# A change to a kernel

A Trainium2 kernel in raw Bass. Each change is traced through the code before it is run; then its result is given, and at the end why.

## The inputs

From the reference program:

~~~python
kernel_name = 'mk_flamingo_gated_d2_seqx_r4_b09ec0'
~~~

The reference program's inputs, by name, type and shape:

~~~text
x: float32 [32, 256, 256]
ctx_1024: float32 [32, 120, 256]
mask_BxS2_bf1: bool [32, 120]
g_xattn: float32 [2]
g_ffn: float32 [2]
L0_xattn_g_x: float32 [256]
L0_xattn_b_x: float32 [256]
L0_xattn_g_l: float32 [256]
L0_xattn_b_l: float32 [256]
L0_xattn_w_q: float32 [256, 512]
L0_xattn_w_kv: float32 [256, 1024]
L0_xattn_w_out: float32 [512, 256]
L0_xattn_g_o: float32 [256]
L0_xattn_b_o: float32 [256]
L0_ffn_Wr: float32 [256, 8]
L0_ffn_br: float32 [8]
L0_ffn_W1: float32 [8, 256, 1024]
L0_ffn_b1: float32 [8, 1024]
L0_ffn_W2: float32 [8, 1024, 256]
L0_ffn_b2: float32 [8, 256]
L1_xattn_Wq: float32 [256, 256]
L1_xattn_bq: float32 [256]
L1_xattn_Wk: float32 [256, 256]
L1_xattn_bk: float32 [256]
L1_xattn_Wv: float32 [256, 256]
L1_xattn_bv: float32 [256]
L1_xattn_Wo: float32 [256, 256]
L1_xattn_bo: float32 [256]
L1_ffn_Wr: float32 [256, 8]
L1_ffn_router_bias: float32 [8]
L1_ffn_Wg: float32 [4, 256, 128]
L1_ffn_Wu: float32 [4, 256, 128]
L1_ffn_Wd: float32 [4, 128, 256]
L1_ffn_conv_w: float32 [4, 1, 256]
L1_ffn_conv_b: float32 [256]
~~~

## The kernel

This version passes the check below. Parts that the changes do not touch are left out, as marked.

~~~python
from contextlib import ExitStack
import numpy as np
import concourse.bass as bass
from concourse import mybir
F32 = mybir.dt.float32
F32R = mybir.dt.float32r
BF16 = mybir.dt.bfloat16
U8 = mybir.dt.uint8
U16 = mybir.dt.uint16
U32 = mybir.dt.uint32
ALU = mybir.AluOpType
ACT = mybir.ActivationFunctionType
AX = mybir.AxisListType
B, S, D = 32, 256, 256
C = 120
P = 128
KD = D // P
QT = S // P
H0, DH = 8, 64
INNER = H0 * DH
KI = INNER // P
NKV = C + S
# ... lines 23 to 33 left out
def at_least(eng, sem, value):
    if not (isinstance(value, int) and value <= 0):
        eng.wait_ge(sem, value)
def by_itself(eng, waited):
    eng.sem_inc(waited, 1)
def batches(eng, step, tail=1):
# ... lines 40 to 49 left out
        last = nc.tensor.matmul(out, stationary(a, t), moving(b, t),
                                start=start and n == 0, stop=stop and n == len(todo) - 1)
# ... lines 52 to 64 left out
def routing(nc, t, keep, ctx):
    def sb(name, shape, dt=F32):
        return ctx.enter_context(nc.sbuf_tensor("r_" + name, shape, dt))
    def sem(name):
        return ctx.enter_context(nc.semaphore("r_" + name))
# ... lines 70 to 110 left out
    small_in, att_lo, mv1_ok, var1_ok, rs1_ok, y1_ok, xb_ok, x1_ok, stats2_ok, mv2_ok, var2_ok, rs2_ok, x2h_ok = (
        sem(s) for s in ("small_in", "att_lo", "mv1_ok", "var1_ok", "rs1_ok", "y1_ok", "xb_ok", "x1_ok", "stats2_ok",
# ... lines 113 to 120 left out
    def rsqrt(eng, b, mean_var, mean_var_ok, n, v, v_ok, r, r_ok, scales, minus_mean=None, shift=None):
# ... lines 122 to 125 left out
        for lo, hi, rows, mul, add in scales:
            nc.gpsimd.tensor_scalar(v[0:rows, lo:hi], mean_var[0:rows, lo:hi, 1], mul, add,
                                    ALU.mult, ALU.add).then_inc(v_ok, 1)
            if shift is not None:
                nc.gpsimd.tensor_scalar(minus_mean[0:rows, lo:hi], mean_var[0:rows, lo:hi, 0], -1.0, 0.0,
# ... lines 131 to 158 left out
    def router_in(eng, b):
        eng.wait_ge(rT_ok, b + 1)
        at_least(eng, logit_ok, b)
        nc.scalar.activation(rT[:], values[:].rearrange("p (k s) -> p k s", k=KD), ACT.Copy) \
# ... lines 163 to 250 left out
             nc.vector.tensor_copy(keep["row"][:, bass.ds(b, 1)].rearrange("p o n -> p (o n)"),
                                   slot[:].rearrange("p t k -> p (t k)")))
        assert step == N_ROUTE
    def router_turn(eng, b, p):
# ... lines 255 to 257 left out
        else:
            eng.wait_ge(att_lo, KI * (b + 1) + 2)
# ... lines 260 to 273 left out
    def router_count(eng, b):
        eng.wait_ge(soft, N_SOFT * (b + 1))
        if not (isinstance(b, int) and b == B - 1):
            eng.wait_ge(att_lo, KI * (b + 2))
# ... lines 278 to 282 left out
    keep["routing"] = {
        "ident": ident, "values": values, "tri": tri, "iota_e": iota_e, "slot0": slot0, "br": br, "wr": wr,
        "tgate": tgate, "minus_half": minus_half, "y1": y1, "xb": xb, "x1": x1, "mv1": mv1,
        "small_in": small_in, "att_lo": att_lo, "mv1_ok": mv1_ok, "y1_ok": y1_ok, "xb_ok": xb_ok, "x1_ok": x1_ok,
# ... lines 287 to 293 left out
def attend(nc, t, keep):
    ctx = ExitStack()
    with ctx:
        def sb(name, shape, dt=F32):
            return ctx.enter_context(nc.sbuf_tensor(name, shape, dt))
        def pb(name, shape):
            return ctx.enter_context(nc.psum_tensor(name, shape, F32))
# ... lines 301 to 307 left out
        small_in, att_lo, mv1_ok, y1_ok, xb_ok, x1_ok, x1_out, soft, route, x2h_ok, logit_ok = (r[n] for n in (
            "small_in", "att_lo", "mv1_ok", "y1_ok", "xb_ok", "x1_ok", "x1_out", "soft", "route", "x2h_ok", "logit_ok"))
        sent = keep["sent"]
        store, rsqrt, norm1, norm2, dispatch = (r[n] for n in ("store", "rsqrt", "norm1", "norm2", "dispatch"))
        x1_standardise, router_in, router_exp = (r[n] for n in ("x1_standardise", "router_in", "router_exp"))
        out_norm, x1_stat, logits_in, logits_shift, choose, counts_in, place = (r[n] for n in (
            "out_norm", "x1_stat", "logits_in", "logits_shift", "choose", "counts_in", "place"))
        router_turn, router_logits, router_count = (r[n] for n in ("router_turn", "router_logits", "router_count"))
        stage_kv = keep["w1_in"]
        wq = sb("a_wq", [P, 2, KD, INNER], F32R)
        wkv = sb("a_wkv", [P, 2, KD, 2 * INNER], F32R)
        wo = sb("a_wo", [P, 2, KI, D], F32R)
        mask_u8 = sb("a_mask_u8", [P, B, C], U8)
        mask_row = sb("a_mask_row", [P, 2, NKV])
        aff = sb("a_aff", [P, 4, KD])
        go = sb("a_go", [P, D])
        bo = sb("a_bo", [P, D])
        gate = sb("a_gate", [P, 4])
        xn = sb("a_xn", [P, 2, QT, D])
        cn = sb("a_cn", [P, 2, D])
        xr = sb("a_xr", [P, 2, QT, D])
        stats = sb("a_stats", [P, 3, 6])
        mv = sb("a_mv", [P, 3, 2])
        var = sb("a_var", [P, 3])
        nm = sb("a_nm", [P, 3])
        rs = sb("a_rs", [P, 3])
        sh = sb("a_sh", [P, 3])
        xh = sb("a_xh", [P, 3, D])
        kvin = sb("a_kvin", [P, KD, NKV])
        kvin2 = sb("a_kvin2", [P, 2, 2, KD, NKV], F32R)
        qT = sb("a_qT", [P, 2, KI, S])
        kT = sb("a_kT", [P, 2, KI, NKV])
        vo = sb("a_vo", [P, 2, 3, KI, 2, DH])
        nmax = sb("a_nmax", [P, 4, 2])
        den = sb("a_den", [P, 4, 2])
        rden = sb("a_rden", [P, 4, 2])
        prob = sb("a_prob", [P, 4, 2, NKV])
        probT = sb("a_probT", [P, 2, 2, 3, S])
        att2 = sb("a_att2", [P, 2, KI, S], F32R)
        zeros = sb("a_zeros", [P, QT * D])
# ... lines 348 to 354 stand in the diff
        w_in = [sem(f"a_w_in{i}") for i in range(4)]
        first_in, mask_in = sem("a_first_in"), sem("a_mask_in")
        w_high, w_low = sem("a_w_high"), sem("a_w_low")
        const_ok = sem("a_const_ok")
        const_g = sem("a_const_g")
        waited = sem("a_waited")
        gate_ok = sem("a_gate_ok")
        zero_ok = sem("a_zero_ok")
        zeroed = sem("a_zeroed")
        xn_in = [sem(f"a_xn_in{i}") for i in range(2)]
        cn_in = [sem(f"a_cn_in{i}") for i in range(2)]
        xr_in = [sem(f"a_xr_in{i}") for i in range(2)]
        stats_ok, mv_ok, var_ok, rs_ok, xh_ok = (sem("a_" + s) for s in
                                                 ("stats_ok", "mv_ok", "var_ok", "rs_ok", "xh_ok"))
        xT_ok, cT_ok, kvx_ok, kvc_ok = (sem("a_" + s) for s in ("xT_ok", "cT_ok", "kvx_ok", "kvc_ok"))
        kvin_hi, kvin_lo = sem("a_kvin_hi"), sem("a_kvin_lo")
        k_made, k_hi, q_made, q_hi, v_made, v_ok = (sem("a_" + s) for s in (
            "k_made", "k_hi", "q_made", "q_hi", "v_made", "v_ok"))
        mrow_ok, rden_ok = sem("a_mrow_ok"), sem("a_rden_ok")
        score_ok, nmax_ok, exp_ok, norm_ok, turned_ok, prob_ok = (
            [sem(f"a_{s}{a}") for a in range(2)] for s in ("score_ok", "nmax_ok", "exp_ok", "norm_ok", "turned_ok",
                                                "prob_ok"))
        pv_made, att_hi = (sem("a_" + s) for s in ("pv_made", "att_hi"))
        out_ok, stats1_ok = (sem("a_" + s) for s in ("out_ok", "stats1_ok"))
        NG = 2 * KI
# ... lines 380 to 386 stand in the diff
            return live(b, B - 1)
        def routed(b):
            return live(b, B - 2)
        ctx.callback(zero_semaphores, nc, sems)
        block = ctx.enter_context(nc.Block())
        def all_steps(eng, step):
            for s in range(6):
                step(s, s % 2)
            with eng.Fori(3, B // 2 - 1) as pair:
                step(pair * 2, 0)
                step(pair * 2 + 1, 1)
            for s in range(B - 2, B + LAST):
                step(s, s % 2)
        @block.sync
        def _(eng):
            def load(b, p):
                at_least(eng, xh_ok, 3 * (b - 1))
                eng.dma_start(xn[:, p], t["x"][bass.ds(b, 1)].rearrange("o (k p) d -> p (o k) d", p=P)) \
                    .then_inc(xn_in[p], 16)
                if not (isinstance(b, int) and b == 0):
                    eng.dma_start(cn[0:C, p], t["ctx"][bass.ds(b, 1)].rearrange("o c d -> c (o d)")) \
                        .then_inc(cn_in[p], 16)
            load(0, 0)
            eng.dma_start(stage_q, t["w_q"].rearrange("(k p) n -> p k n", p=P)).then_inc(w_in[0], 16)
            for n in range(2):
                eng.dma_start(stage_kv[:, :, n * INNER:(n + 1) * INNER],
                              t["w_kv"][:, n * INNER:(n + 1) * INNER].rearrange("(k p) n -> p k n", p=P)) \
                    .then_inc(w_in[1 + n], 16)
            load(1, 1)
            eng.dma_start(mask_u8[:], t["mask"].partition_broadcast(P)).then_inc(mask_in, 16)
            small = [(tri[:].bitcast(U16), t["tri"]),
                     (iota_e[:], t["iota_e"]), (slot0[:], t["slot0"]),
                     (go[:], t["g_o"].partition_broadcast(P)), (bo[:], t["b_o"].partition_broadcast(P)),
                     (br[:], t["br"].partition_broadcast(P)),
                     (gate[:, 0:2], t["g_xattn"].partition_broadcast(P)),
                     (gate[:, 2:4], t["g_ffn"].partition_broadcast(P)),
                     (wr[:], t["Wr0"].rearrange("(k p) n -> p k n", p=P))]
            assert len(small) == N_SMALL
            for dst, src in small:
                eng.dma_start(dst, src).then_inc(small_in, 16)
# ... lines 427 to 438 left out
            def load_rows(g):
                for p in range(2):
                    eng.wait_ge(sent[p], 16 * 2 * QT * 8)
                eng.dma_start(keep["rows"][:, g], t["slots"][g * CH:(g + 1) * CH].rearrange("(k p) d -> p k d", p=P)) \
                    .then_inc(keep["rows_in"][g], 16)
            eng.wait_ge(zero_ok, 1)
            def clear_slots(n):
                rows = P * 10
                eng.dma_start(t["slots"][n * rows:(n + 1) * rows].rearrange("(p r t) d -> p r (t d)", p=P, t=2),
# ... lines 448 to 475 left out
        def _(eng):
# ... lines 477 to 485 left out
            def residual(b, p):
                eng.wait_ge(xr_in[p], 16 * (b // 2 + 1))
                if isinstance(b, int) and b == 0:
                    eng.wait_ge(const_ok, N_CONST)
# ... lines 490 to 510 left out
        def _(eng):
# ... lines 512 to 516 left out
            nc.scalar.activation(wq[:, 0], stage_q, ACT.Copy).then_inc(w_high, 1)
            eng.wait_ge(w_in[1], 16)
            nc.scalar.activation(wkv[:, 0, :, 0:INNER], stage_kv[:, :, 0:INNER], ACT.Copy).then_inc(w_high, 1)
# ... lines 520 to 529 left out
            def affine_x(b):
                eng.wait_ge(xT_ok, b + 1)
                at_least(eng, kvin_lo, 2 * b - 1)
                for k in range(KD):
                    nc.scalar.activation(kvin[:, k, C:NKV], work[0][:, k * S:(k + 1) * S], ACT.Identity,
                                         bias=aff[:, 1, k:k + 1], scale=aff[:, 0, k:k + 1]).then_inc(kvx_ok, 1)
            def affine_c(b):
                eng.wait_ge(cT_ok, b + 1)
                at_least(eng, kvin_lo, 2 * b)
                for k in range(KD):
                    nc.scalar.activation(kvin[:, k, 0:C], values[:, k * C:(k + 1) * C], ACT.Identity,
                                         bias=aff[:, 3, k:k + 1], scale=aff[:, 2, k:k + 1]).then_inc(kvc_ok, 1)
            def kvin_high(b, p, part):
                lo, hi, made = ((C, NKV, kvx_ok), (0, C, kvc_ok))[part]
                eng.wait_ge(made, KD * (b + 1))
                at_least(eng, k_made, KI * (b - 1))
                at_least(eng, q_made, 2 * (b - 1))
                at_least(eng, v_made, 3 * (b - 1))
                nc.scalar.activation(kvin2[:, p, 0, :, lo:hi], kvin[:, :, lo:hi], ACT.Copy).then_inc(kvin_hi, 1)
            def k_high(b, p, m):
                eng.wait_ge(k_made, KI * b + m + 1)
                for a in range(2):
                    at_least(eng, score_ok[a], NG * (b - 1))
                nc.scalar.activation(kT[:, p, m], work[0][:, 0:NKV], ACT.Copy).then_inc(k_hi, 1)
            def q_high(b, p, i):
                eng.wait_ge(q_made, 2 * b + 2 - i)
                for a in range(2):
                    at_least(eng, score_ok[a], NG * (b - 1))
                nc.scalar.activation(qT[:, p, 2 * i:2 * i + 2], work[1][:].rearrange("p (m s) -> p m s", m=2),
                                     ACT.Copy, scale=DH ** -0.5).then_inc(q_hi, 1)
            def v_out(b, p, j):
                eng.wait_ge(v_made, 3 * b + 3 - j)
                at_least(eng, pv_made, KI * (b - 1))
                rows = C if j == 2 else P
                nc.scalar.activation(vo[0:rows, p, j].rearrange("p m a d -> p (m a d)"),
                                     work[0 if j == 0 else 1][0:rows], ACT.Copy).then_inc(v_ok, 1)
            def exps(b, u, a):
                eng.wait_ge(nmax_ok[a], NG * b + u + 1)
                nc.scalar.activation(prob[:, u % 4, a], prob[:, u % 4, a], ACT.Exp,
                                     bias=nmax[:, u % 4, a:a + 1], scale=-1.0,
                                     accum_out=den[:, u % 4, a:a + 1]).then_inc(exp_ok[a], 1)
# ... lines 571 to 577 stand in the diff
                at_least(eng, out_ok, b)
                nc.scalar.activation(att2[:, 0, m], values[:, 0:S], ACT.Copy).then_inc(att_hi, 1)
            def w1_higher(n):
                eng.wait_ge(keep["w1_loaded"], 16 * KD)
                nc.scalar.activation(keep["w1"][:, 0, n], stage_kv[:, n], ACT.Copy).then_inc(keep["w_high"], 1)
            def step(s, p):
                q = 1 - p
                if isinstance(s, int) and s == 2:
                    eng.wait_ge(small_in, 16 * N_SMALL)
                    nc.scalar.activation(tgate[:], gate[:], ACT.Tanh).then_inc(gate_ok, 1)
                if isinstance(s, int) and s == 3:
                    eng.wait_ge(w_in[3], 16)
                    nc.scalar.activation(wo[:, 0], stage_o, ACT.Copy).then_inc(w_high, 1)
                if live(s - 2):
                    k_high(s - 2, p, 3)
                if live(s - 3):
                    att_high(s - 3, 3)
                if live(s - 2):
                    v_out(s - 2, p, 1)
                    turned_out(s - 2, 1, 0)
                if live(s - 1):
                    kvin_high(s - 1, q, 1)
                if live(s - 2):
                    exps(s - 2, 3, 1)
                    exps(s - 2, 4, 0)
                    exps(s - 2, 4, 1)
                    v_out(s - 2, p, 0)
                    turned_out(s - 2, 2, 0)
                    exps(s - 2, 5, 1)
                    exps(s - 2, 5, 0)
                if live(s - 1):
                    k_high(s - 1, q, 0)
                if live(s - 2):
                    att_high(s - 2, 0)
                    turned_out(s - 2, 3, 0)
                    exps(s - 2, 6, 1)
                if live(s - 1):
                    q_high(s - 1, q, 1)
                if live(s):
                    standardise(s, p)
                if isinstance(s, int) and s == 0:
                    eng.wait_ge(w_in[2], 16)
                    nc.scalar.activation(wkv[:, 0, :, INNER:], stage_kv[:, :, INNER:], ACT.Copy).then_inc(w_high, 1)
# ... lines 621 to 657 left out
                    exps(s - 1, 2, 0)
                if here(s - 3):
                    router_exp(eng, s - 3)
                if live(s):
                    affine_c(s)
                if live(s - 1):
                    exps(s - 1, 3, 0)
                    exps(s - 1, 2, 1)
                    turned_out(s - 1, 0, 0)
                if live(s):
                    kvin_high(s, p, 0)
            all_steps(eng, step)
        @block.vector
        def _(eng):
            def stat(b, p):
                eng.wait_ge(xn_in[p], 16 * (b // 2 + 1))
                eng.wait_ge(cn_in[p], 16 * (b // 2 + 1))
                at_least(eng, rs_ok, 2 * b)
                for k in range(QT):
                    nc.vector.bn_stats(stats[:, k], xn[:, p, k]).then_inc(stats_ok, 1)
                nc.vector.bn_stats(stats[0:C, 2], cn[0:C, p]).then_inc(stats_ok, 1)
                eng.wait_ge(stats_ok, 3 * (b + 1))
                by_itself(eng, waited)
                for k, rows in ((0, P), (1, P), (2, C)):
                    nc.vector.bn_aggr(mv[0:rows, k], stats[0:rows, k]).then_inc(mv_ok, 1)
            def kvin_low(b, p, part):
                lo, hi = ((C, NKV), (0, C))[part]
                eng.wait_ge(kvin_hi, 2 * b + part + 1)
                nc.vector.tensor_tensor(kvin2[:, p, 1, :, lo:hi], kvin[:, :, lo:hi],
                                        kvin2[:, p, 0, :, lo:hi].bitcast(F32), ALU.subtract).then_inc(kvin_lo, 1)
            def mask_line(b, p):
                if isinstance(b, int) and b == 0:
                    eng.wait_ge(mask_in, 16)
                for a in range(2):
                    at_least(eng, nmax_ok[a], NG * (b - 1))
                nc.vector.tensor_scalar(mask_row[:, p, 0:C], mask_u8[:, bass.ds(b, 1)].rearrange("p o c -> p (o c)"),
                                        -1.0, MASKED, ALU.add, ALU.mult).then_inc(mrow_ok, 1)
            def row_max(b, p, u, a):
                at_least(eng, turned_ok[a], NG * b + u - 3)
                if u == 0:
# ... lines 698 to 704 stand in the diff
                for a in range(2):
                    eng.wait_ge(exp_ok[a], NG * b + u + 1)
                nc.vector.reciprocal(rden[:, u % 4], den[:, u % 4]).then_inc(rden_ok, 1)
            def normalise(b, u, a):
                eng.wait_ge(rden_ok, NG * b + u + 1)
                nc.vector.tensor_scalar(prob[:, u % 4, a], prob[:, u % 4, a], rden[:, u % 4, a:a + 1], None, ALU.mult) \
                    .then_inc(norm_ok[a], 1)
# ... lines 712 to 718 stand in the diff
                nc.vector.tensor_tensor(att2[:, 1, m], values[:, 0:S], att2[:, 0, m].bitcast(F32),
                                        ALU.subtract).then_inc(att_lo, 1)
            def out_stat(b):
                eng.wait_ge(out_ok, b + 1)
                for k in range(QT):
                    nc.vector.bn_stats(stats1[:, k], work[1][:, k * D:(k + 1) * D]).then_inc(stats1_ok, 1)
                eng.wait_ge(stats1_ok, QT * (b + 1))
                by_itself(eng, waited)
                for k in range(QT):
                    nc.vector.bn_aggr(mv1[:, k], stats1[:, k]).then_inc(mv1_ok, 1)
            def out_centre(b):
                eng.wait_ge(mv1_ok, QT * (b + 1))
                for k in range(QT):
                    nc.vector.scalar_tensor_tensor(y1[:, k], work[1][:, k * D:(k + 1) * D], mv1[:, k, 0:1], go[:],
                                                   ALU.subtract, ALU.mult).then_inc(y1_ok, 1)
            def w1_lower(n):
                eng.wait_ge(keep["w_high"], n + 1)
                nc.vector.tensor_tensor(keep["w1"][:, 1, n], stage_kv[:, n], keep["w1"][:, 0, n].bitcast(F32),
                                        ALU.subtract).then_inc(keep["w_low"], 1)
            def weights_lower(n, both, whole):
# ... lines 739 to 745 stand in the diff
                if isinstance(s, int) and s == 1:
                    weights_lower(0, wq[:], stage_q)
                    weights_lower(1, wkv[:, :, :, 0:INNER], stage_kv[:, :, 0:INNER])
                    weights_lower(2, wkv[:, :, :, INNER:], stage_kv[:, :, INNER:])
                    kvin_low(0, 0, 0)
                    kvin_low(0, 0, 1)
                if isinstance(s, int) and s == 2:
                    eng.wait_ge(small_in, 16 * N_SMALL)
                    eng.wait_ge(gate_ok, 1)
                    nc.vector.tensor_scalar(go[:], go[:], tgate[:, 0:1], None, ALU.mult).then_inc(const_ok, 1)
                    nc.vector.tensor_scalar(bo[:], bo[:], tgate[:, 0:1], None, ALU.mult).then_inc(const_ok, 1)
                    nc.vector.tensor_copy(keep["gate"][:], tgate[:]).then_inc(const_ok, 1)
                if isinstance(s, int) and s == 3:
                    weights_lower(3, wo[:], stage_o)
                if live(s - 1):
                    mask_line(s - 1, q)
                if live(s - 2):
                    normalise(s - 2, 2, 1)
                if live(s - 3):
                    att_low(s - 3, 3)
                if isinstance(s, int) and s == B + 2:
                    w1_lower(1)
                if live(s - 2):
                    row_max(s - 2, p, 4, 1)
                    row_max(s - 2, p, 4, 0)
                    row_max(s - 2, p, 5, 0)
                    normalise(s - 2, 2, 0)
                if live(s):
                    stat(s, p)
                if live(s - 2):
                    turned_out(s - 2, 1, 1)
                    row_max(s - 2, p, 5, 1)
                    over_sum(s - 2, 3)
                if live(s - 1) and not (isinstance(s, int) and s == 1):
                    kvin_low(s - 1, q, 0)
                    kvin_low(s - 1, q, 1)
                if live(s - 3):
                    out_stat(s - 3)
                if live(s - 2):
                    over_sum(s - 2, 4)
# ... lines 786 to 865 left out
        def _(eng):
            def turn_x(b):
                eng.wait_ge(xh_ok, 3 * (b + 1))
                at_least(eng, k_hi, KI * (b - 1) + 3)
# ... lines 870 to 874 left out
            def turn_c(b):
                eng.wait_ge(xh_ok, 3 * (b + 1))
                at_least(eng, att_lo, KI * (b - 2) + 3)
# ... lines 878 to 881 left out
            def project_k(b, p, m):
# ... lines 883 to 885 left out
                elif m == 3:
                    eng.wait_ge(k_hi, KI * b + 3)
                    if not (isinstance(b, int) and b >= B - 1):
                        eng.wait_ge(kvx_ok, KD * (b + 2))
                else:
                    eng.wait_ge(k_hi, KI * b + m)
                cols = slice(m * P, (m + 1) * P)
                split_product(nc, work[0][:, 0:NKV], lambda a, k: wkv[:, a, k, cols],
                              lambda a, k: kvin2[:, p, a, k, :], KD).then_inc(k_made, 1)
            def project_q(b, p, i):
                if i == 1:
                    eng.wait_ge(kvin_lo, 2 * (b + 1) - 1)
                    at_least(eng, y1_ok, QT * (b - 1))
                    at_least(eng, v_ok, 3 * b - 1)
                else:
                    eng.wait_ge(q_hi, 2 * b + 1)
                for m in range(2):
                    cols = slice((2 * i + m) * P, (2 * i + m + 1) * P)
                    last = split_product(nc, work[1][:, m * S:(m + 1) * S], lambda a, k: wq[:, a, k, cols],
                                         lambda a, k: kvin2[:, p, a, k, C:NKV], KD)
                last.then_inc(q_made, 1)
            def project_v(b, p, j):
                if j == 2:
                    eng.wait_ge(q_hi, 2 * b + 2)
                    eng.wait_ge(kvin_lo, 2 * (b + 1))
                elif j == 1:
                    eng.wait_ge(v_ok, 3 * b + 1)
                else:
                    eng.wait_ge(k_hi, KI * b + 4)
                if isinstance(b, int) and b == 0:
                    eng.wait_ge(w_low, 3)
                _, lo, hi = VALUE_ROWS[j]
                split_product(nc, work[0 if j == 0 else 1][0:hi - lo, :], lambda a, k: kvin2[:, p, a, k, lo:hi],
                              lambda a, k: wkv[:, a, k, INNER:], KD).then_inc(v_made, 1)
            def scores(b, p, u):
                m, i = u // 2, u % 2
                if i == 0:
                    eng.wait_ge(k_hi, KI * b + m + 1)
                    eng.wait_ge(q_hi, 2 * (b + 1))
                for a in range(2):
# ... lines 926 to 938 stand in the diff
                for a in range(2):
                    eng.wait_ge(prob_ok[a], NG * b + 2 * m + 2)
                if m == 0:
                    eng.wait_ge(v_ok, 3 * (b + 1))
                    at_least(eng, route, N_ROUTE * (b - 2) + 1)
                    if isinstance(b, int) and b == 0:
                        eng.wait_ge(kvc_ok, KD * 2)
                    if isinstance(b, int) and b == 1:
                        eng.wait_ge(att_lo, KI)
                elif m == 1:
                    eng.wait_ge(att_lo, KI * b + 1)
                elif m == 2:
                    eng.wait_ge(att_lo, KI * b + 2)
                    at_least(eng, soft, N_SOFT * (b - 1) + 1)
                else:
                    eng.wait_ge(att_lo, KI * b + 3)
                    if not (isinstance(b, int) and b >= B - 2):
                        eng.wait_ge(kvc_ok, KD * (b + 3))
                for j, lo, hi in VALUE_ROWS:
                    for a in range(2):
                        last = nc.tensor.matmul(values[64 * a:64 * a + 64, 0:S], vo[0:hi - lo, p, j, m, a],
                                                probT[0:hi - lo, m % 2, a, j], start=j == 0, stop=j == 2)
                last.then_inc(pv_made, 1)
            def output(b):
                if isinstance(b, int) and b == 0:
                    eng.wait_ge(w_low, 4)
                if isinstance(b, int) and b == B - 1:
# ... lines 966 to 974 stand in the diff
                last.then_inc(out_ok, 1)
            def step(s, p):
                q = 1 - p
                if isinstance(s, int) and s == 0:
# ... lines 979 to 985 stand in the diff
                    turn_prob(s - 2, 1, 0)
                    project_v(s - 2, p, 0)
                    turn_prob(s - 2, 1, 1)
                if live(s - 3):
                    output(s - 3)
                if live(s - 2):
                    turn_prob(s - 2, 2, 0)
                if routed(s - 4):
                    router_count(eng, s - 4)
                if live(s - 2):
                    scores(s - 2, p, 6)
                    scores(s - 2, p, 7)
                    turn_prob(s - 2, 2, 1)
                if live(s - 1):
                    project_k(s - 1, q, 0)
                if live(s - 2):
                    times_v(s - 2, p, 0)
                    turn_prob(s - 2, 3, 0)
                if live(s - 1):
                    project_q(s - 1, q, 1)
                    project_k(s - 1, q, 1)
                if live(s - 2):
                    turn_prob(s - 2, 3, 1)
                if live(s - 1):
                    project_q(s - 1, q, 0)
                if live(s - 2):
                    turn_prob(s - 2, 4, 0)
                    times_v(s - 2, p, 1)
                    turn_prob(s - 2, 4, 1)
                if live(s - 1):
                    scores(s - 1, q, 0)
                    scores(s - 1, q, 1)
                if live(s - 2):
                    turn_prob(s - 2, 5, 0)
                if here(s - 3):
                    router_turn(eng, s - 3, q)
                if live(s - 1):
                    project_v(s - 1, q, 2)
                if live(s - 2):
                    turn_prob(s - 2, 5, 1)
                if here(s - 3):
                    router_logits(eng, s - 3)
                if live(s - 1):
                    project_k(s - 1, q, 2)
                if live(s - 2):
                    turn_prob(s - 2, 6, 0)
                if live(s - 1):
                    scores(s - 1, q, 2)
                    scores(s - 1, q, 3)
                if live(s - 2):
                    turn_prob(s - 2, 6, 1)
                    times_v(s - 2, p, 2)
                if live(s):
                    turn_x(s)
                if live(s - 2):
                    turn_prob(s - 2, 7, 0)
                if live(s - 1):
                    project_v(s - 1, q, 1)
                if live(s - 2):
                    turn_prob(s - 2, 7, 1)
                if live(s):
                    turn_c(s)
                if live(s - 1):
                    project_k(s - 1, q, 3)
                    turn_prob(s - 1, 0, 0)
                if live(s - 2):
                    times_v(s - 2, p, 3)
                if live(s - 1):
                    turn_prob(s - 1, 0, 1)
# ... lines 1055 to 1061 stand in the diff
FIRST_ROWS_DONE = (E0 - 1) * NC + 1
LATE = (("WqT", KD * D), ("WkT", KD * D), ("WvT", KD * D), ("WoT", KD * D),
        ("Wg", EM * KD * P), ("Wu", EM * KD * P), ("Wd", EM * D), ("Wr1", KD * E1))
LATE_AT = {name: sum(size for _, size in LATE[:n]) for n, (name, _) in enumerate(LATE)}
LATE_SIZE = sum(size for _, size in LATE)
SPLIT_SIZE = 2 * EM * KD * P
def experts(nc, t, keep):
    ctx = ExitStack()
    with ctx:
        def sb(name, shape, dt=F32):
            return ctx.enter_context(nc.sbuf_tensor(name, shape, dt))
        def pb(name, shape):
            return ctx.enter_context(nc.psum_tensor(name, shape, F32))
        sems = []
        def sem(name):
            sems.append(ctx.enter_context(nc.semaphore(name)))
            return sems[-1]
        w1_in = keep["w1_in"]
        w2_in = keep["w2_in"]
        w1 = [keep["w1"], sb("e_w1", [P, 2, KD, HID], F32R)]
        w2 = sb("e_w2", [P, 2, 2, KH, D], F32R)
        b1, b2, rows = keep["b1"], keep["b2"], keep["rows"]
        ident = keep["ident"]
        early, r = keep["early"], keep["routing"]
        rowsT = sb("e_rowsT", [P, 2, 2, KD, CH], F32R)
        hidden = sb("e_hidden", [P, KH, CH])
        hidden2 = sb("e_hidden2", [P, 2, 2, KH, CH], F32R)
        y = sb("e_y", [P, 2, 2, D])
        turned = pb("e_turned", [P, KD * CH])
        first = pb("e_first", [P, 4, 512])
        second = [pb(f"e_second{i}", [P, 2, D]) for i in range(2)]
        w_in = [sem(f"e_w_in{i}") for i in range(KD)] + keep["w2_loaded"]
        waited = sem("e_waited")
        w_high, w_low, rows_in = keep["w_high"], keep["w_low"], keep["rows_in"]
        turned_ok, rows_high, rows_low = sem("e_turned_ok"), sem("e_rows_high"), sem("e_rows_low")
        first_ok, relu_ok, hid_high, hid_low = (sem("e_" + s) for s in
                                                ("first_ok", "relu_ok", "hid_high", "hid_low"))
        second_ok, y_ok = sem("e_second_ok"), sem("e_y_ok")
        y_out = [sem(f"e_y_out{i}") for i in range(2)]
        late, late2 = keep["late"], keep["late2"]
# ... lines 1102 to 1123 left out
        def _(eng):
# ... lines 1125 to 1132 left out
            def load_rows(g, q):
# ... lines 1134 to 1137 left out
                eng.dma_start(rows[:, q], t["slots"][bass.ts(g, CH)].rearrange("(k p) d -> p k d", p=P)) \
# ... lines 1139 to 1143 left out
            for name, size in LATE:
# ... lines 1145 to 1148 left out
                elif name == "Wd":
# ... lines 1150 to 1184 left out
        def _(eng):
            def split(e, p, n):
# ... lines 1187 to 1190 left out
                nc.scalar.activation(dst, src, ACT.Copy).then_inc(w_high, 1)
            def rows_higher(g, q):
                eng.wait_ge(turned_ok, g + 1)
                at_least(eng, first_ok, 4 * (g - 1))
                nc.scalar.activation(rowsT[:, q, 0], turned[:], ACT.Copy).then_inc(rows_high, 1)
# ... lines 1196 to 1213 left out
            def step(g, e, p, c, q, left):
# ... lines 1215 to 1223 left out
                elif c < PIECES:
                    eng.wait_ge(late_in, 16 * len(LATE))
                    nc.scalar.activation(late_piece(c)[1], late_piece(c)[0], ACT.Copy).then_inc(late_high, 1)
            rounds(eng, step)
        @block.vector
        def _(eng):
# ... lines 1230 to 1233 left out
            def rows_lower(g, q):
                eng.wait_ge(rows_high, g + 1)
                nc.vector.tensor_tensor(rowsT[:, q, 1], turned[:].rearrange("p (k s) -> p k s", k=KD),
# ... lines 1237 to 1263 left out
            def step(g, e, p, c, q, left):
# ... lines 1265 to 1279 left out
                elif c < PIECES:
# ... lines 1281 to 1290 left out
        def _(eng):
            def turn(g, q):
                eng.wait_ge(rows_in[q], 16 * (g // 2 + 1))
                at_least(eng, rows_low, g)
                for k in range(KD):
                    for i in range(2):
                        last = nc.tensor.transpose(turned[:, k * CH + i * P:k * CH + (i + 1) * P],
                                                   rows[:, q, i, k * P:(k + 1) * P], ident[:])
# ... lines 1299 to 1324 left out
            def step(g, e, p, c, q, left):
                if left >= 1:
# ... lines 1327 to 1330 left out
                    elif c < NC - 1:
# ... lines 1332 to 1341 left out
def opening(nc, t, keep, ctx):
    def sb(name, shape, dt=F32):
        return ctx.enter_context(nc.sbuf_tensor("o_" + name, shape, dt))
    def sem(name):
        return ctx.enter_context(nc.semaphore("o_" + name))
    early = keep["early"] = {}
    for name, shape in (("iota_e", [P, E1]), ("heads", [P, P]), ("bq", [P, KD]), ("bk", [P, KD]), ("bv", [P, D]),
                        ("bo", [P, D]), ("rbias", [P, E1]), ("conv_w", [P, KD, KC]), ("conv_b", [P, KD]),
                        ("minus_half", [P, 2]), ("cin", [P, 2, D]), ("xa", [P, QT, D]), ("stats3", [P, QT, 6]),
                        ("mv3", [P, QT, 2]), ("var3", [P, QT]), ("nm3", [P, QT]), ("rs3", [P, QT]),
                        ("sh3", [P, QT])):
# ... lines 1353 to 1359 left out
    row = [sb(f"row{i}", [P, QT * 2], U32) for i in range(2)]
# ... lines 1361 to 1395 left out
    def gather(eng, b, p, rows=E0 * SLOTS):
        at_least(eng, x2_ok, QT * (b - 1))
        nc.gpsimd.tensor_copy(row[p][:], keep["row"][:, bass.ds(b, 1)].rearrange("p o n -> p (o n)")) \
# ... lines 1399 to 1401 left out
        for n in range(QT * 2):
            nc.gpsimd.indirect_dma_start(
                out=picked[p][:, n], out_offset=None, in_=t["answers"][0:rows],
                in_offset=bass.IndirectOffsetOnAxis(ap=row[p][:, n:n + 1], axis=0),
                bounds_check=rows - 1, oob_is_err=False).then_inc(picked_in[p], 16)
# ... lines 1407 to 1441 left out
def finish(nc, t, keep):
    ctx = ExitStack()
    with ctx:
        def sb(name, shape, dt=F32):
            return ctx.enter_context(nc.sbuf_tensor(name, shape, dt))
        def pb(name, shape):
            return ctx.enter_context(nc.psum_tensor(name, shape, F32))
# ... lines 1449 to 1461 left out
        qT = sb("f_qT", [P, KD, S])
# ... lines 1463 to 1499 left out
        gates = [pb(f"f_gates{i}", [P, 512]) for i in range(QT)]
        ups = [pb(f"f_ups{i}", [P, 512]) for i in range(QT)]
        total = pb("f_total", [P, 512])
        bank_x = pb("f_bank_x", [P, 512])
        bank_c = pb("f_bank_c", [P, 512])
# ... lines 1505 to 1553 left out
        def live(b, last=B):
# ... lines 1555 to 1630 left out
        def _(eng):
            eng.wait_ge(small_in, 16 * N_SMALL_F)
            eng.wait_ge(const_g, 2)
            def context_turned(b):
# ... lines 1635 to 1637 left out
                nc.scalar.activation(cT[:], bank_c[:, 0:KD * C].rearrange("p (k s) -> p k s", k=KD), ACT.Copy) \
# ... lines 1639 to 1655 left out
            def hidden_turned(b, i):
                eng.wait_ge(hid_made[i], b + 1)
                at_least(eng, down_made[i], b)
                nc.scalar.activation(hidT[:, i], gates[i][:].rearrange("p (e s) -> p e s", e=EM), ACT.Copy,
                                     scale=0.5).then_inc(hidT_ok[i], 1)
            def x_turned(b):
                eng.wait_ge(x3T_ok, b + 1)
                at_least(eng, q_made, b)
                nc.scalar.activation(xT[:], bank_x[:].rearrange("p (k s) -> p k s", k=KD), ACT.Copy) \
# ... lines 1665 to 1672 left out
            def x4_turned(b):
                eng.wait_ge(x4_made, b + 1)
                at_least(eng, up_made[1], b)
                nc.scalar.activation(x4T[:, 0], bank_t[:].rearrange("p (k s) -> p k s", k=KD), ACT.Copy) \
                    .then_inc(x4T_high, 1)
            def keys_turned(b):
                eng.wait_ge(kT_made, b + 1)
                at_least(eng, cx_made, b)
                nc.scalar.activation(kp[:], bank_c[0:C, 0:D], ACT.Copy).then_inc(kp_ok, 1)
            def x4_padded(b):
# ... lines 1683 to 1685 left out
                nc.scalar.activation(x4p[:, :, KC - 1:], bank_t[:].rearrange("p (k s) -> p k s", k=KD), ACT.Copy) \
                    .then_inc(x4p_ok, 1)
            def queries_out(b):
                eng.wait_ge(q_made, b + 1)
                at_least(eng, a_made, b)
                for k in range(KD):
                    nc.scalar.activation(qT[:, k], bank_x[:, k * S:(k + 1) * S], ACT.Identity,
# ... lines 1693 to 1704 left out
            def attended_out(b):
                eng.wait_ge(a_made, b + 1)
                at_least(eng, out_made, b)
                nc.scalar.activation(aT[:], bank_x[:].rearrange("p (k s) -> p k s", k=KD), ACT.Copy) \
# ... lines 1709 to 1893 left out
        def _(eng):
# ... lines 1895 to 1930 left out
            def keys(b):
# ... lines 1932 to 1977 left out
            def attended(b):
                eng.wait_ge(cx_ok, KD * (b + 1))
                eng.wait_ge(q_ok, KD * (b + 1))
                for m in range(KD):
                    last = product(bank_x[:, m * S:(m + 1) * S], lambda _: cx[:, m], lambda _: qT[:, m], 1)
# ... lines 1983 to 1992 left out
            def step(s, p):
# ... lines 1994 to 2004 left out
                if live(s - 2):
                    turn3(s - 2)
                    keys(s - 2)
# ... lines 2008 to 2034 left out
def build(nc, t):
    with ExitStack() as ctx:
        keep = {
            "weight": ctx.enter_context(nc.sbuf_tensor("keep_weight", [P, B, QT * 2], F32)),
            "row": ctx.enter_context(nc.sbuf_tensor("keep_row", [P, B, QT * 2], U32)),
            "gate": ctx.enter_context(nc.sbuf_tensor("keep_gate", [P, 4], F32)),
            "sent": [ctx.enter_context(nc.semaphore(f"sent{i}")) for i in range(2)],
            "picked_in": [ctx.enter_context(nc.semaphore(f"picked_in{i}")) for i in range(2)],
            "late_in": ctx.enter_context(nc.semaphore("late_in")),
            "late_high": ctx.enter_context(nc.semaphore("late_high")),
            "late_low": ctx.enter_context(nc.semaphore("late_low")),
        }
        keep["bank"] = ctx.enter_context(nc.psum_tensor("keep_bank", [P, 512], F32))
# ... lines 2048 to 2050 left out
        keep["b1"] = ctx.enter_context(nc.sbuf_tensor("keep_b1", [P, KH, E0], F32))
        keep["b2"] = ctx.enter_context(nc.sbuf_tensor("keep_b2", [P, E0, D], F32))
        keep["rows"] = ctx.enter_context(nc.sbuf_tensor("keep_rows", [P, 2, 2, D], F32))
# ... lines 2054 to 2119 left out
~~~

## The check

Each version is built for the chip and then run in the instruction-level simulator with its race detector on. The run must end, and the outputs must be finite and agree with the reference within bounds. A version can fail by a data race, a semaphore race, a deadlock, NaN or inf, wrong values, a read of memory that it has not written, or a refusal by the build. The simulator fills memory that was never written with NaN and refuses most reads of bytes that still belong to an earlier tile. The race detector takes semaphore waits and drains, with what follows from them, as order. Queue order serves between TensorE's matmuls and transposes, except in the row-tile case below; on another engine it does not order a compute instruction's write after an earlier compute instruction's read, whatever the distance. It also counts as data races, when nothing orders them, two engines on one PSUM bank and 32-partition quadrant, reads included; two matmuls from different row tiles of one tiling mode into one bank and quadrant; and two Pool instructions in which different Q7 cores both read or both write the same 16 partitions, the cores being counted from each operand's start partition. A wait on an engine's compute instruction covers its earlier compute instructions. Most reads of SBUF or PSUM bytes last written under another tensor's name are refused, padding included.

## Change 1, to the kernel above

~~~diff
--- before.py
+++ after.py
@@ -348,7 +348,7 @@
         stage_q = prob[:].rearrange("p s a n -> p (s a n)")[:, 0:KD * INNER].rearrange("p (k n) -> p k n", k=KD)
         stage_o = x1[:].rearrange("p a k d -> p (a k) d")
         stats1 = sb("a_stats1", [P, QT, 6])
-        score = [pb(f"a_score{i}", [P, 512]) for i in range(4)]
+        score = pb("a_score", [P, 4, 512])
         turned = pb("a_turned", [P, 512])
         work = [pb(f"a_work{i}", [P, 512]) for i in range(2)]
         SCORE_AT = tuple((u % 2 * 2, u % 2 * 2 + 1) for u in range(8))
@@ -380,7 +380,7 @@
         VALUE_ROWS = ((0, C, C + P), (1, C + P, NKV), (2, 0, C))
         N_CLEAR = E0 * SLOTS // (P * 10)
         LAST = 3
-        turned_keys = turned[:, 0:3 * P].rearrange("p (j q) -> p j q", j=3)
+        turned_keys = (turned[:, 0:3 * P].rearrange("p (j q) -> p j q", j=3), score[:, 0:3, 3 * P:4 * P])
         def live(b, last=B):
             return not isinstance(b, int) or 0 <= b < last
         def here(b):
@@ -571,7 +571,7 @@
             def turned_out(b, u, a):
                 eng.wait_ge(turned_ok[a], NG * b + u + 1)
                 at_least(eng, pv_made, KI * b + u // 2 - 1)
-                nc.scalar.activation(probT[:, u // 2 % 2, a, :, u % 2 * P:(u % 2 + 1) * P], turned_keys, ACT.Copy) \
+                nc.scalar.activation(probT[:, u // 2 % 2, a, :, u % 2 * P:(u % 2 + 1) * P], turned_keys[a], ACT.Copy) \
                     .then_inc(prob_ok[a], 1)
             def att_high(b, m):
                 eng.wait_ge(pv_made, KI * b + m + 1)
@@ -698,7 +698,7 @@
                     eng.wait_ge(mrow_ok, b + 1)
                 eng.wait_ge(score_ok[a], NG * b + u + 1)
                 by_itself(eng, waited)
-                nc.vector.tensor_tensor_reduce(prob[:, u % 4, a], score[SCORE_AT[u][a]][:, 0:NKV], mask_row[:, p],
+                nc.vector.tensor_tensor_reduce(prob[:, u % 4, a], score[:, SCORE_AT[u][a], 0:NKV], mask_row[:, p],
                                                -1.0, 3.0e38, ALU.add, ALU.min,
                                                nmax[:, u % 4, a:a + 1]).then_inc(nmax_ok[a], 1)
             def over_sum(b, u):
@@ -712,7 +712,7 @@
             def turned_out(b, u, a):
                 eng.wait_ge(turned_ok[a], NG * b + u + 1)
                 at_least(eng, pv_made, KI * b + u // 2 - 1)
-                nc.vector.tensor_copy(probT[:, u // 2 % 2, a, :, u % 2 * P:(u % 2 + 1) * P], turned_keys) \
+                nc.vector.tensor_copy(probT[:, u // 2 % 2, a, :, u % 2 * P:(u % 2 + 1) * P], turned_keys[a]) \
                     .then_inc(prob_ok[a], 1)
             def att_low(b, m):
                 eng.wait_ge(att_hi, KI * b + m + 1)
@@ -739,7 +739,8 @@
                 eng.wait_ge(w_high, n + 1)
                 nc.vector.tensor_tensor(both[:, 1], whole, both[:, 0].bitcast(F32), ALU.subtract) \
                     .then_inc(w_low, 1)
-            nc.vector.memset(turned[:], 0.0).then_inc(const_ok, 1)
+            for keys in turned_keys:
+                nc.vector.memset(keys, 0.0).then_inc(const_ok, 1)
             nc.vector.memset(mask_row[:, :, C:NKV], 0.0).then_inc(const_ok, 1)
             def step(s, p):
                 q = 1 - p
@@ -926,13 +927,13 @@
                     at_least(eng, nmax_ok[a], NG * b + u - 1)
                 for a in range(2):
                     rows = slice(64 * a, 64 * a + 64)
-                    nc.tensor.matmul(score[SCORE_AT[u][a]][:, 0:NKV], qT[rows, p, m, i * P:(i + 1) * P],
+                    nc.tensor.matmul(score[:, SCORE_AT[u][a], 0:NKV], qT[rows, p, m, i * P:(i + 1) * P],
                                      kT[rows, p, m], start=True, stop=True).then_inc(score_ok[a], 1)
             def turn_prob(b, u, a):
                 eng.wait_ge(norm_ok[a], NG * b + u + 1)
-                at_least(eng, prob_ok[1 - a], NG * b + u + a)
+                at_least(eng, prob_ok[a], NG * b + u)
                 for j, lo, hi in VALUE_ROWS:
-                    last = nc.tensor.transpose(turned[0:hi - lo, j * P:(j + 1) * P], prob[:, u % 4, a, lo:hi],
+                    last = nc.tensor.transpose(turned_keys[a][0:hi - lo, j], prob[:, u % 4, a, lo:hi],
                                                ident[:])
                 last.then_inc(turned_ok[a], 1)
             def times_v(b, p, m):
@@ -966,9 +967,12 @@
                     eng.wait_ge(y1_ok, QT * b)
                 else:
                     eng.wait_ge(v_ok, 3 * b + 5)
-                eng.wait_ge(att_lo, KI * (b + 1))
-                for i in range(QT):
-                    for k in range(KI):
+                for k in range(KI):
+                    if k == 0:
+                        eng.wait_ge(att_lo, KI * b + 3)
+                    elif k == KI - 1:
+                        eng.wait_ge(att_lo, KI * (b + 1))
+                    for i in range(QT):
                         last = split_product(nc, work[1][:, i * D:(i + 1) * D],
                                              lambda a, _: att2[:, a, k, i * P:(i + 1) * P],
                                              lambda a, _: wo[:, a, k], 1, start=k == 0, stop=k == KI - 1)
@@ -979,7 +983,7 @@
                     eng.wait_ge(first_in, 16 * N_FIRST)
                 if isinstance(s, int) and s == 1:
                     eng.wait_ge(w_low, 2)
-                    eng.wait_ge(const_ok, 1)
+                    eng.wait_ge(const_ok, 2)
                 if live(s - 2):
                     scores(s - 2, p, 4)
                     scores(s - 2, p, 5)
@@ -1055,7 +1059,7 @@
             all_steps(eng, step)
 N_FIRST = 5
 N_SMALL = 9
-N_CONST = 5
+N_CONST = 6
 CH = 2 * P
 NC = SLOTS // CH
 PIECES = 4
~~~

### Trace

**1. The hunks in order.**
- `score` changes from four one-bank tensors to one `[P, 4, 512]` tensor, four banks of 2 KiB.
- `turned_keys` becomes a pair: `[0]` is the old `turned` bank, and `[1]` is `score[:, 0:3, 384:512]`, in score banks 0, 1 and 2.
- ACT `turned_out` reads `turned_keys[a]`.
- `row_max` indexes `score[:, SCORE_AT[u][a], 0:NKV]`.
- DVE `turned_out` reads `turned_keys[a]`.
- Two memsets replace one, each adding 1 to `const_ok`.
- `scores` writes the new index form. `turn_prob` waits on `prob_ok[a]` at `NG*b+u` and writes `turned_keys[a]`.
- `output` runs k outside and i inside, with split waits on `att_lo`.
- PE waits for `const_ok` 2 instead of 1, and `N_CONST` goes from 5 to 6.

**2. Shapes and space.** NKV = 120+256 = 376. Score columns 0..375 and transposed columns 384..511 do not overlap in bytes. PSUM use is unchanged, since four banks stay four banks. The three-bank view has shape [128, 3, 128], the same as the destination `probT[..., a, :, 128 columns]`. Each transpose writes 128 fp32 columns inside one bank. The operands are legal: VectorE and ScalarE may read and write fp32 in PSUM, and `row_max` takes only its score operand from PSUM. This closes.

**3. Constants.** DVE increments: two memsets of keys, one of `mask_row`, then `go`, `bo` and `keep["gate"]`, making 6, which equals `N_CONST`. PE waits for 2, and both key memsets are first in the DVE queue. Rows 120..127 of slice j=2 are therefore written before `turned_out` reads all 128 partitions. `score` banks 0..2 are cleared only in columns 384..511, and no `row_max` reads past 375. Nothing here fails.

**4. Reuse of each key buffer by `turn_prob`.** For a=1, u=1, the wait is `prob_ok[1]` at 8b+1, which means that the evacuation of (u=0, a=1) is complete. For a=0, `prob_ok[0]` at 8b+1 says the same of its own buffer. At b=0, u=0 the value is 0 and the wait is skipped, with the memset covered by `const_ok` 2. The bytes of the key buffers are safely reused.

**5. Do the banks stay apart between engines?** The key bytes for a=1 now share banks 0..2 with the scores. The PSUM page of the Trainium skill says that two different engines on one bank and 32-partition quadrant collide even at disjoint columns, reads included, so column separation closes nothing.
Take b=0, s=2. `SCORE_AT[4]` = (0,1) and `SCORE_AT[5]` = (2,3). PE order is `scores(4)`, `scores(5)`, `turn_prob(1,0)`, `project_v(0)`, `turn_prob(1,1)`. DVE order is `mask_line`, `normalise(2,1)`, `row_max(4,1)`, `row_max(4,0)`, `row_max(5,0)`, `normalise(2,0)`, `stat`, `turned_out(1,1)`, `row_max(5,1)`.
`row_max(5,0)` reads bank 2. `turn_prob(1,1)` writes banks 0, 1 and 2 on all quadrants.

**6. Can `turn_prob(0,1,1)` be ordered after `row_max(0,5,0)`?** PE waits for `norm_ok[1]` at 2 and `prob_ok[1]` at 1. The step-2 DVE code for b=0 begins with `normalise(s-2, 2, 1)`, so the increment for (1,1) precedes `row_max(5,0)`. The `prob_ok[1]` value 1 is the evacuation of u=0, whose caller stands in left-out lines; it too must precede the u=1 chain and says nothing of row 5. `project_v(0)` waits for `k_hi` at 4, from `k_high(3)`, the first ACT entry of this step's printed sequence for b=0; it waits for `k_made` and old `score_ok`. `scores(5)` waits for `nmax_ok` at 4 only. None of these requires `row_max(5,0)`.

**7. Can the order be the other way?** `row_max(5,0)` waits for `turned_ok[0]` at 5-3 = 2, which is `turn_prob(1,0)`, and for `score_ok[0]` at 6, which is `scores(5)`. Both come before `turn_prob(1,1)` in the PE queue. A wait covers earlier instructions, not later ones. Likewise `row_max(4,1)` on bank 1 waits for `turned_ok[1]` at 1 and `score_ok[1]` at 5. So a DVE read and a PE write on bank 2, with the same quadrants, are unordered.

**8. Is it confined to that pair?** `turned_out(0,1,1)` on DVE reads banks 0..2. PE later issues `scores(6)` into banks 0 and 1, waiting for `nmax_ok[a]` at 5, met by `row_max(4,a)` ahead of `turned_out(1,1)`. The intervening `turn_prob(2,0)` needs `norm_ok[0]` at 3, which is `normalise(2,0)`, also ahead of it, and `prob_ok[0]` at 2. That is a second unordered pair. `scores(7)` waits for `nmax_ok[1]` at 6, whose `row_max(5,1)` follows `turned_out(1,1)`, so banks 2 and 3 close there. The middle steps repeat both pairs with the `norm_ok`, `prob_ok`, `nmax_ok`, `turned_ok` and `score_ok` counts raised by 8b, and the last batch, b=31 at s=33, still issues the same sequence.

**9. Score clears against key data.** A score matmul with `start=True` clears bits for the bank but not data, and transposes here do not accumulate. Bits therefore do no harm to the key columns.

**10. The `output` loop.** `work[1]` is one 2 KiB bank: i=0 takes columns 0..255 and i=1 takes 256..511. The order is now (k=0,i=0), (k=0,i=1), (k=1,i=0), and so on. The first product of (0,0) starts; then (0,1) starts and clears the bits of the whole bank, those of i=0 included. At (1,0), `start` is false and the bits are clear, so its first matmul overwrites the k=0 partial sum of i=0. Later terms accumulate. Rows of i=0 lose the k=0 head pair for every batch. In the old order, group i=0 was finished before i=1 cleared bits. On a chip these are finite wrong values, first produced at s=3.

**11. The `att_lo` split.** For k=0..2 the wait is KI*b+3, covering low parts 0..2, and for k=3 it is KI*(b+1). `att2[:, 0, m]` is written before its low part. No fault there. The start of `output` does not alter the two findings.

**12. Weighing.** Two faults are found. On a chip the lost partial sum is certain. The bank conflict exists in the order relation already for b=0 at s=2, before any `output`, and the race detector judges by waits rather than by timing luck. The forecast is a data race: a PE transpose into score banks 0..2 against DVE `row_max` of those banks, or `scores(6)` against DVE `turned_out`.

Verdict before the run: it fails with a data race (chance of passing: 3 in 100).

### Result

The version failed with a data race.

~~~text
PsumBankConflict: PSUM bank conflict (core 0): PE WRITE(a_score) and the earlier DVE READ(a_score) both use PSUM bank 1, partitions 0-31, and nothing orders them: the earlier instruction is DVE instruction #33 and engine PE is only synchronized with DVE instructions through #32.
Prior Instruction I-2211 : DVE TENSOR_TENSOR_REDUCE_ADD_MIN out=[dt.float32@a_prob_set+1504:[[3008, 128], [1, 376]], dt.float32@a_nmax_set+4:[[8, 128], [1, 1]]] in=[dt.float32@a_score_set:[[2048, 128], [1, 376]], dt.float32@a_mask_row_set:[[752, 128], [1, 376]], 300000000000000000000000000000000000000, -1] isa_opcode=174 verify=True op_name=TENSOR_TENSOR_REDUCE_ADD_MIN rd1_en=True subdim=0 shape=CustomDveShape.TTSS imm2=0.0 row=1 perf_max=0 stateful=False 
Current Instruction I-4905 :  PE Matmult wait:S[a_norm_ok1]>=1 out=[dt.float32@a_score_set+384:[[2048, 128], [1, 128]]] in=[dt.float32@keep_ident_set:[[128, 128], [1, 128]], dt.float32@a_prob_set+496:[[3008, 128], [1, 128]]] start_tensor_calc=True stop_tensor_calc=True is_transpose=True tile_size=(128, 128) tile_position=(0, 0) 
~~~

## Why change 1 failed

Another version passed the same check. Against the failing version (the hunks that bear on the fault; 6 others are left out):

~~~diff
--- before.py
+++ after.py
@@ -348,7 +348,7 @@
         stage_q = prob[:].rearrange("p s a n -> p (s a n)")[:, 0:KD * INNER].rearrange("p (k n) -> p k n", k=KD)
         stage_o = x1[:].rearrange("p a k d -> p (a k) d")
         stats1 = sb("a_stats1", [P, QT, 6])
-        score = pb("a_score", [P, 4, 512])
+        score = [pb(f"a_score{i}", [P, 512]) for i in range(4)]
         turned = pb("a_turned", [P, 512])
         work = [pb(f"a_work{i}", [P, 512]) for i in range(2)]
         SCORE_AT = tuple((u % 2 * 2, u % 2 * 2 + 1) for u in range(8))
@@ -380,7 +380,7 @@
         VALUE_ROWS = ((0, C, C + P), (1, C + P, NKV), (2, 0, C))
         N_CLEAR = E0 * SLOTS // (P * 10)
         LAST = 3
-        turned_keys = (turned[:, 0:3 * P].rearrange("p (j q) -> p j q", j=3), score[:, 0:3, 3 * P:4 * P])
+        turned_keys = turned[:, 0:3 * P].rearrange("p (j q) -> p j q", j=3)
         def live(b, last=B):
             return not isinstance(b, int) or 0 <= b < last
         def here(b):
@@ -927,13 +926,13 @@
                     at_least(eng, nmax_ok[a], NG * b + u - 1)
                 for a in range(2):
                     rows = slice(64 * a, 64 * a + 64)
-                    nc.tensor.matmul(score[:, SCORE_AT[u][a], 0:NKV], qT[rows, p, m, i * P:(i + 1) * P],
+                    nc.tensor.matmul(score[SCORE_AT[u][a]][:, 0:NKV], qT[rows, p, m, i * P:(i + 1) * P],
                                      kT[rows, p, m], start=True, stop=True).then_inc(score_ok[a], 1)
             def turn_prob(b, u, a):
                 eng.wait_ge(norm_ok[a], NG * b + u + 1)
-                at_least(eng, prob_ok[a], NG * b + u)
+                at_least(eng, prob_ok[1 - a], NG * b + u + a)
                 for j, lo, hi in VALUE_ROWS:
-                    last = nc.tensor.transpose(turned_keys[a][0:hi - lo, j], prob[:, u % 4, a, lo:hi],
+                    last = nc.tensor.transpose(turned[0:hi - lo, j * P:(j + 1) * P], prob[:, u % 4, a, lo:hi],
                                                ident[:])
                 last.then_inc(turned_ok[a], 1)
             def times_v(b, p, m):
@@ -967,12 +966,11 @@
                     eng.wait_ge(y1_ok, QT * b)
                 else:
                     eng.wait_ge(v_ok, 3 * b + 5)
-                for k in range(KI):
-                    if k == 0:
-                        eng.wait_ge(att_lo, KI * b + 3)
-                    elif k == KI - 1:
-                        eng.wait_ge(att_lo, KI * (b + 1))
-                    for i in range(QT):
+                eng.wait_ge(att_lo, KI * b + 3)
+                for i in range(QT):
+                    for k in range(KI):
+                        if i == 0 and k == KI - 1:
+                            eng.wait_ge(att_lo, KI * (b + 1))
                         last = split_product(nc, work[1][:, i * D:(i + 1) * D],
                                              lambda a, _: att2[:, a, k, i * P:(i + 1) * P],
                                              lambda a, _: wo[:, a, k], 1, start=k == 0, stop=k == KI - 1)
~~~

The message names `turn_prob(0, 0, 1)`. Its input `a_prob_set+496` is 376 + 120, that is u=0, a=1, rows from C=120, and its output `a_score_set+384` is slice j=0 of `turned_keys[1]`.

The DVE read writes `a_prob_set+1504` = 2·752 and `a_nmax_set+4`, so it is `row_max` for b=0, u=2, a=0. It reads `score[:, 0, 0:NKV]`, since `SCORE_AT[2]` is (0, 1). Columns 0..375 and 384..511 are disjoint, but both lie in one 2 KiB bank.

The transpose waits for `norm_ok[1]` at 1, and `at_least(eng, prob_ok[a], NG * b + u)` is 0, so it emits nothing. By the message, PE is ordered only through DVE #32, while the read is #33. #32 is likely `normalise` for u=0, a=1; its caller is left out.

The deciding rule comes from the PSUM page: two engines must not use one bank and quadrant together, even at disjoint columns. The message applies it.

The repair puts the keys of both heads back into `turned`, a tensor apart from the `score` banks, and the transposes write there again. With one shared buffer, `prob_ok[1 - a]` orders its reuse. This is a cure.

A chip can be harmed. The page measured TensorE writes overlapping VectorE reads: `PSUM_COLLISION`, status 1004 and wrong read data. Whether these two overlap in time was not run.

The trace in hindsight. Step 5 decided it: "column separation closes nothing", with steps 6 and 7 showing that no wait orders the sides.

The trace did miss the earlier instance. The reported pair, `turn_prob(0, 0, 1)` against `row_max` u=2, a=0, belongs to s=1, whereas the trace followed u=1 against u=5 at s=2. Step 4 passed the skipped wait at b=0, u=0 and tested only reuse of the key bytes.

Step 6 leaned on left-out lines for the evacuation of u=0. The repetition in step 8 passes through `router_count`, which is partly left out, and the head of `output`.

The result settles the bank-sharing doubt. It does not test step 10's lost k=0 sum. That fault follows from the zero-region rule but was not run; the passing version lacks it, since i is the outer loop again.

To carry over. When spare columns of a PSUM bank are given to a second user, check every pair of engines on that bank and quadrant for a wait, from the first trip where `at_least` emits nothing, and do not count disjoint columns as separation.
